# A change to a kernel

A Trainium2 kernel in Tile. Each change is traced through the code before it is run; then its result is given, and at the end why.

## The kernel

This version passes the check below.

~~~python
import math
from contextlib import ExitStack
import concourse.bass as bass
import concourse.tile as tile
from concourse import mybir
from concourse._compat import with_exitstack
from concourse.masks import make_identity
F32 = mybir.dt.float32
F32R = mybir.dt.float32r
BF16 = mybir.dt.bfloat16
AF = mybir.ActivationFunctionType
ALU = mybir.AluOpType
AX = mybir.AxisListType
P = 128
NHEADS = 16
DK = 8
NG = 4
HR = 32
NPC = 3
HV = 32
GROUPS = (3, 4, 4, 3, 2)
SPG = max(GROUPS)
BIG = 3.0e38
LEAD = 20
LN_EPS = 1e-5
DEN_MIN = 1e-9
JITTER2 = 0.02
@with_exitstack
def post_ln_layer(
    ctx: ExitStack,
    tc: tile.TileContext,
    x: bass.AP,
    wqT: bass.AP,
    bq: bass.AP,
    wkT: bass.AP,
    bk: bass.AP,
    wvT: bass.AP,
    bv: bass.AP,
    woT: bass.AP,
    bo: bass.AP,
    gateT: bass.AP,
    w1T: bass.AP,
    w2T: bass.AP,
    w3T: bass.AP,
    out: bass.AP,
):
    nc = tc.nc
    B, L, D = x.shape
    E, F = w1T.shape[1], w1T.shape[2]
    NT = L // P
    NFC = F // P
    SCALE = 1.0 / math.sqrt(DK)
    assert D == P and L == 512 and NT == 4
    const = ctx.enter_context(tc.tile_pool(name="const", bufs=1))
    work = ctx.enter_context(tc.tile_pool(name="work", bufs=2))
    small = ctx.enter_context(tc.tile_pool(name="small", bufs=2))
    ps = ctx.enter_context(tc.tile_pool(name="ps", bufs=1, space=bass.MemoryType.PSUM))
    group = ctx.enter_context(tc.tile_pool(name="group", bufs=3))
    dram = ctx.enter_context(tc.tile_pool(name="dram", bufs=2, space=bass.MemoryType.DRAM))
    banks = ps.tile([P, 8, 512], F32, name="banks")
    SCORES, MAXIMA, HIDDEN, ELSE, AV = 0, 2, 4, 6, 7
    freed = {k: 0 for k in range(AV)}
    held = []
    shared = [True]
    dealt = [0]
    def age(*ks):
        return min(dealt[0] - freed[k] if k in freed else -1 for k in ks)
    def take(k):
        del freed[k]
        return k
    def release(*ks):
        for k in ks:
            assert k not in freed
            freed[k] = dealt[0]
    def take_pair(home):
        if shared[0] and (home != HIDDEN or AV in freed):
            home = max((SCORES, MAXIMA, HIDDEN), key=lambda k: age(k, k + 1))
        k = home
        return take(k), take(k + 1)
    def pair(ks):
        return banks[:, ks[0] : ks[1] + 1, :]
    def one(dtype=F32):
        def worth(k):
            return age(k, k ^ 1) - 800 if k < ELSE else min(age(k), 800)
        k = max((k for k in sorted(freed) if shared[0] or k >= ELSE), key=worth)
        held.append(take(k))
        bank = banks[:, k, :]
        return bank if dtype == F32 else bank.bitcast(dtype)
    def mm(out, lhsT, rhs, start=True, stop=True):
        nc.tensor.matmul(out, lhsT, rhs, start=start, stop=stop)
        dealt[0] += 2 * rhs.shape[-1]
    class Counted:
        ISSUE = 150
        walked = 0
        def __getattr__(self, name):
            op = getattr(nc.vector, name)
            def counted(*args, **kwargs):
                wide = max(a[:].free_size() for a in args if hasattr(a, "shape"))
                self.walked += wide + self.ISSUE
                return op(*args, **kwargs)
            return counted
    dve = Counted()
    def turned(out, src, identity):
        nc.tensor.transpose(out, src, identity)
        dealt[0] += P
    ident = const.tile([P, P], F32, name="ident")
    make_identity(nc, ident)
    xts = {}
    def load_x(b):
        xt = work.tile([P, NT, D], F32, tag="xt", name=f"xt{b}", bufs=3)
        nc.sync.dma_start(xt, x[b].rearrange("(p t) d -> p t d", t=NT))
        xts[b] = xt
    load_x(0)
    dense = const.tile([P, 4, D], F32, name="dense")
    for i, w in enumerate((wqT, wkT, wvT, woT)):
        nc.sync.dma_start(dense[:, i, :], w)
    gate = const.tile([P, E], F32, name="gate")
    nc.sync.dma_start(gate, gateT)
    bvb = const.tile([P, D], F32, name="bvb")
    nc.sync.dma_start(bvb, bv.partition_broadcast(P))
    bob = const.tile([P, D], F32, name="bob")
    nc.sync.dma_start(bob, bo.partition_broadcast(P))
    bqk = const.tile([P, 2], F32, name="bqk")
    for i, bias in enumerate((bq, bk)):
        nc.sync.dma_start(bqk[:, i : i + 1], bias.rearrange("(d o) -> d o", o=1))
    NOPS = 3
    qts, kts, mts = [], [], []
    for i in range(NOPS):
        qts.append(const.tile([P, 2, L], F32R, name=f"qt{i}"))
        kts.append(const.tile([P, 2, L], F32R, name=f"kt{i}"))
        mts.append(const.tile([P, 2, L], BF16, name=f"mt{i}"))
    ones_b = const.tile([P, P], BF16, name="ones_b")
    nc.gpsimd.memset(ones_b, 1.0)
    ident_b = const.tile([P, P], BF16, name="ident_b")
    dve.tensor_copy(ident_b, ident)
    keymask = const.tile([P, 1], F32, name="keymask")
    dve.memset(keymask, 1.0)
    dve.memset(keymask[0:1, :], 0.0)
    vaugs = []
    for i in range(2):
        va = const.tile([P, NT, NHEADS, HV], F32, name=f"vaug{i}")
        nc.gpsimd.memset(va, 0.0)
        nc.gpsimd.memset(va[:, :, :, 16:18], 2.0)
        dve.tensor_scalar(
            va[:, 0, :, 17:18], va[:, 0, :, 17:18], keymask, None, ALU.mult
        )
        vaugs.append(va)
    revidx = const.tile([P, E], F32, name="revidx")
    for e in range(E):
        dve.memset(revidx[:, e : e + 1], float(E - e))
    mhalf = const.tile([P, NT], F32, name="mhalf")
    dve.memset(mhalf, -0.5)
    WROW = 2 * F + NFC * D
    wcat = dram.tile([E * P, WROW], F32, name="wcat")
    def concat_weights():
        rows = wcat.rearrange("(e p) c -> p e c", p=P)
        nc.sync.dma_start(rows[:, :, 0:F], w1T)
        nc.sync.dma_start(rows[:, :, F : 2 * F], w3T)
        nc.sync.dma_start(rows[:, :, 2 * F : WROW], w2T.rearrange("p e c d -> p e (c d)"))
    def tiles_of(cap):
        return 2 * cap // P + E - 1
    CAP = SPG * L
    JT = CAP // P
    KT = tiles_of(CAP)
    before = const.tile([P, P], F32, name="before")
    nc.gpsimd.memset(before, 1.0)
    nc.gpsimd.affine_select(
        before, before, pattern=[[1, P]], compare_op=ALU.is_gt, fill=0.0, base=0,
        channel_multiplier=-1,
    )
    zeros = const.tile([P, 512], F32, name="zeros")
    nc.gpsimd.memset(zeros, 0.0)
    ones = const.tile([P, P], F32, name="ones")
    nc.gpsimd.memset(ones, 1.0)
    ones8 = const.tile([P, E], F32, name="ones8")
    dve.memset(ones8, 1.0)
    zero8 = const.tile([P, E], F32, name="zero8")
    dve.memset(zero8, 0.0)
    edge = const.tile([P, JT], F32, name="edge")
    for j in range(JT):
        dve.memset(edge[:, j : j + 1], float(j * P))
    kidx = const.tile([P, KT], F32, name="kidx")
    for k in range(KT):
        dve.memset(kidx[:, k : k + 1], float(k))
    pidx_i = const.tile([P, 1], mybir.dt.int32, name="pidx_i")
    nc.gpsimd.iota(pidx_i, pattern=[[0, 1]], base=0, channel_multiplier=1)
    pidx = const.tile([P, 1], F32, name="pidx")
    dve.tensor_copy(pidx, pidx_i)
    def transposed(dst, src_tiles):
        for t, s in enumerate(src_tiles):
            turned(dst[:, t * P : (t + 1) * P], s, ident)
    def layernorm(dst, z, tag):
        st = small.tile([P, NT, 6], F32, tag="lnst", name=f"lnst{tag}")
        mv = small.tile([P, NT, 2], F32, tag="lnmv", name=f"lnmv{tag}")
        for t in range(NT):
            dve.bn_stats(st[:, t, :], z[:, t, :])
            if t % 2 == 1:
                yield None
        for t in range(NT):
            dve.bn_aggr(mv[:, t, :], st[:, t, :])
        rs = small.tile([P, NT], F32, tag="lnrs", name=f"lnrs{tag}")
        dve.tensor_scalar_add(rs, mv[:, :, 1], LN_EPS)
        nc.gpsimd.tensor_tensor(rs, rs, mhalf, ALU.pow)
        yield None
        yield None
        off = small.tile([P, NT], F32, tag="lnoff", name=f"lnoff{tag}")
        dve.scalar_tensor_tensor(off, mv[:, :, 0], -1.0, rs, ALU.mult, ALU.mult)
        for t in range(NT):
            nc.scalar.activation(
                dst[:, t, :], z[:, t, :], AF.Identity, bias=off[:, t : t + 1],
                scale=rs[:, t : t + 1],
            )
    ONE = "one"
    PAIR = "pair"
    TURN = "turn"
    NOW = "now"
    SCORE = 680
    qkrows, xTs, vas, xbs, nms, oTs = {}, {}, {}, {}, {}, {}
    def project(b):
        xt = xts[b]
        yield ONE
        pt = one()
        transposed(pt, [xt[:, t, :] for t in range(NT)])
        xT = work.tile([P, L], F32, tag="xT", name=f"xT{b}", bufs=3)
        nc.scalar.copy(xT, pt)
        xTs[b] = xT
        qkrows[b] = [
            dram.tile([NHEADS, HR, L], F32, tag=f"{n}row", name=f"{n}row{b}") for n in "qk"
        ]
        for i, rows in enumerate(qkrows[b]):
            yield ONE
            qk = one()
            mm(qk, dense[:, i, :], xT)
            hi = work.tile([P, L], F32R, tag=f"hi{i}", name=f"hi{i}_{b}", bufs=1)
            nc.scalar.activation(hi, qk, AF.Identity, bias=bqk[:, i : i + 1])
            lo = work.tile([P, L], F32R, tag=f"lo{i}", name=f"lo{i}_{b}", bufs=1)
            dve.scalar_tensor_tensor(
                lo, qk, bqk[:, i : i + 1], hi.bitcast(F32), ALU.add, ALU.subtract
            )
            for r, src in enumerate(((hi, lo, lo, hi), (hi, lo, hi, lo))[i]):
                nc.sync.dma_start(rows[:, DK * r : DK * r + DK, :], src.bitcast(F32))
    def values(b):
        yield ONE
        xt, xT = xts.pop(b), xTs.pop(b)
        xb = work.tile([P, NT, D], F32, tag="xb", name=f"xb{b}", bufs=3)
        nc.gpsimd.tensor_tensor(
            xb, xt, bob.unsqueeze(1).to_broadcast([P, NT, D]), ALU.add
        )
        va = vaugs[b % 2]
        pv = one()
        for t in range(NT):
            mm(pv[:, t * D : (t + 1) * D], xT[:, t * P : (t + 1) * P], dense[:, 2, :])
        dve.tensor_tensor(
            va[:, :, :, 0:DK],
            pv.rearrange("p (t h d) -> p t h d", t=NT, d=DK),
            bvb.rearrange("p (h d) -> p h d", d=DK).unsqueeze(1).to_broadcast([P, NT, NHEADS, DK]),
            ALU.add,
        )
        nc.gpsimd.tensor_copy(va[:, 1:NT, :, DK : 2 * DK], va[:, 1:NT, :, 0:DK])
        dve.tensor_scalar(
            va[:, 0, :, DK : 2 * DK], va[:, 0, :, 0:DK], keymask, None, ALU.mult
        )
        xbs[b], vas[b] = xb, va
    def operands(b, half):
        return tuple(o[(2 * b + half) % NOPS] for o in (qts, kts, mts))
    def load_operands(b, half):
        for o, rows in zip(operands(b, half), qkrows[b]):
            nc.sync.dma_start(
                o.bitcast(F32),
                rows[8 * half : 8 * half + 8, :, :].rearrange("(s j) r l -> (j r) s l", j=4),
            )
    def maxima(b, n):
        half, s, t, m = n // 16, n // 8 % 2, n // 2 % 4, 1 - n % 2
        qt, kt, _ = operands(b, half)
        if n % 16 == 0:
            nms[b, half] = small.tile([P, NT, 2, 4], F32, tag="nm", name=f"nm{b}_{half}")
        ks = take_pair(MAXIMA)
        pm = pair(ks)
        for u in range(2):
            at = slice(HR * (2 * m + u), HR * (2 * m + u + 1))
            nc.tensor.matmul(
                pm[:, u, :], qt[at, s, t * P : (t + 1) * P], kt[at, s, :], start=True, stop=True
            )
        dealt[0] += SCORE // 2
        return ks, nms[b, half][:, t, s, 2 * m : 2 * m + 2]
    def reduce_maxima(ks, nm):
        dve.tensor_reduce(nm, pair(ks), AX.X, ALU.max, negate=True)
        release(*ks)
    def put_maxima(b, half):
        yield NOW
        nm = nms.pop((b, half)).rearrange("p t s j -> p t j s")
        pc = small.tile([P, NT, 4, NPC, 2], BF16, tag="pc", name=f"pc{b}_{half}")
        for r in range(NPC):
            dve.tensor_copy(pc[:, :, :, r, :], nm)
            if r < NPC - 1:
                rest = small.tile([P, NT, 4, 2], F32, tag="rest", name=f"rest{b}_{half}_{r}")
                dve.tensor_tensor(rest, nm, pc[:, :, :, r, :], ALU.subtract)
                nm = rest
        yield ONE
        n = 8 * NPC
        pm = one(BF16)
        for t in range(NT):
            turned(
                pm[0:n, t * P : (t + 1) * P],
                pc[:, t, :, :, :].rearrange("p j r s -> p (j r s)"), ident_b,
            )
        mT = work.tile([n, L], BF16, tag="mT", name=f"mT{b}_{half}", bufs=1)
        nc.scalar.copy(mT, pm[0:n, 0:L])
        mt = operands(b, half)[2]
        for j in range(4):
            nc.sync.dma_start(
                mt[HR * j : HR * j + NPC, :, :], mT[2 * NPC * j : 2 * NPC * (j + 1), :]
            )
    exs = {}
    def scores(b, n):
        g, c, m = n // 8, n // 2 % 4, n % 2
        qt, kt, mt = operands(b, g // 2)
        ks = take_pair(SCORES)
        pc = pair(ks)
        for first in (True, False):
            for u in range(2):
                at = HR * (2 * m + u)
                if first:
                    nc.tensor.matmul(
                        pc[:, u, :], ones_b[at : at + NPC, :], mt[at : at + NPC, g % 2, :],
                        start=True, stop=False,
                    )
                else:
                    nc.tensor.matmul(
                        pc[:, u, :], kt[at : at + HR, g % 2, c * P : (c + 1) * P],
                        qt[at : at + HR, g % 2, :], start=False, stop=True,
                    )
            if first:
                yield
        dealt[0] += SCORE // 2
        yield ks
    def exponentials(b, n, ks):
        ex = work.tile([P, 2, L], F32, tag="ex", name=f"ex{b}_{n}", bufs=4)
        nc.scalar.activation(ex, pair(ks), AF.Exp, scale=SCALE)
        release(*ks)
        exs[b, n] = ex
    def weighted(b, n):
        g, c = n // 8, n // 2 % 4
        av, ex = banks[:, AV, :], (exs.pop((b, n)), exs.pop((b, n + 1)))
        for j in range(4):
            nc.tensor.matmul(
                av[32 * j : 32 * j + 32, :], vas[b][:, c, 4 * g + j, :], ex[j // 2][:, j % 2, :],
                start=(c == 0), stop=(c == NT - 1),
            )
        dealt[0] += 2 * L
        if c == NT - 1:
            oT = work.tile([P, L], F32, tag="oT", name=f"oT{b}_{g}", bufs=5)
            nc.scalar.copy(oT, av)
            oTs[b, g] = oT
    def after_attention(b, grp):
        at = work.tile([P, NT, D], F32, tag="at", name=f"at{b}", bufs=1)
        aw = work.tile([P, NT, NHEADS, 18], F32, tag="aw", name=f"aw{b}", bufs=1)
        for t in range(NT):
            yield ONE
            po = one()
            transposed(po, [oTs[b, g][:, t * P : (t + 1) * P] for g in range(NG)])
            nc.scalar.copy(aw[:, t, :, :], po.rearrange("p (h r) -> p h r", r=HV)[:, :, 0:18])
        yield None
        n = NT * NHEADS
        heads = aw.rearrange("p t h r -> p (t h) r")
        dve.scalar_tensor_tensor(
            heads[:, :, 17], heads[:, :, 16], DEN_MIN, heads[:, :, 17], ALU.mult, ALU.max
        )
        den = small.tile([P, n, 2], F32, tag="den", name=f"den{b}")
        dve.reciprocal(den, heads[:, :, 16:18])
        yield None
        both = work.tile([P, n, 2, DK], F32, tag="both", name=f"both{b}", bufs=1)
        dve.tensor_tensor(
            both,
            heads[:, :, 0:16].rearrange("p h (s d) -> p h s d", d=DK),
            den.unsqueeze(3).to_broadcast([P, n, 2, DK]),
            ALU.mult,
        )
        nc.gpsimd.tensor_tensor(
            at.rearrange("p t (h d) -> p (t h) d", d=DK), both[:, :, 0, :], both[:, :, 1, :], ALU.add
        )
        yield None
        yield ONE
        pa = one()
        transposed(pa, [at[:, t, :] for t in range(NT)])
        aT = work.tile([P, L], F32, tag="aT", name=f"aT{b}", bufs=1)
        nc.scalar.copy(aT, pa)
        yield ONE
        pa = one()
        for t in range(NT):
            mm(pa[:, t * D : (t + 1) * D], aT[:, t * P : (t + 1) * P], dense[:, 3, :])
        z = work.tile([P, NT, D], F32, tag="z", name=f"z{b}")
        dve.tensor_tensor(
            z, pa.rearrange("p (t d) -> p t d", d=D), xbs.pop(b), ALU.add
        )
        yield None
        x1 = work.tile([P, NT, D], F32, tag="x1", name=f"x1_{b}")
        yield from layernorm(x1, z, f"a{b}")
        nc.sync.dma_start(grp.x1[b - grp.first], x1.rearrange("p t d -> p (t d)"))
        yield ONE
        px = one()
        transposed(px, [x1[:, t, :] for t in range(NT)])
        x1T = work.tile([P, L], F32, tag="x1T", name=f"x1T{b}", bufs=1)
        nc.scalar.copy(x1T, px)
        yield from route(b, x1, x1T, grp)
        if b == grp.first + grp.size - 1:
            yield None
            yield from plan(grp)
            ready.append(grp)
    class Group:
        def __init__(self, g):
            self.g, self.size, self.first = g, GROUPS[g], sum(GROUPS[:g])
            self.cap = self.size * L
            self.tiles = tiles_of(self.cap)
            self.puts = f"puts{g}"
            self.xg = xgs[g % 2][0 : E * self.cap, :]
            self.yg = dram.tile([KT * P, D], F32, tag="yg", name=f"yg{g}")[0 : self.tiles * P, :]
            self.x1 = dram.tile([SPG, P, NT * D], F32, tag="x1d", name=f"x1d{g}", bufs=3)
            self.wts = group.tile([P, SPG, 2, NT], F32, tag="wts", name=f"wts{g}")
            self.rank = group.tile([P, SPG, 2, NT], F32, tag="rk", name=f"rk{g}")
            self.oh = group.tile([P, SPG, 2 * NT, E], F32, tag="oh", name=f"oh{g}")
            self.count = zero8
            self.last = False
    xgs = []
    for i in range(2):
        xgs.append(dram.tile([E * CAP, D], F32, name=f"xg{i}", bufs=1))
    CLEARS = 8
    def clear(i, part):
        rows = E * CAP // CLEARS
        wide = rows * D // P
        nc.sync.dma_start(
            xgs[i][part * rows : (part + 1) * rows, :]
            .rearrange("(p r) d -> p (r d)", p=P).rearrange("p (n c) -> p n c", c=512),
            zeros.unsqueeze(1).to_broadcast([P, wide // 512, 512]),
        )
    def route(b, x1, x1T, grp):
        i = b - grp.first
        yield ONE
        pg = one()
        for t in range(NT):
            mm(pg[:, t * E : (t + 1) * E], x1T[:, t * P : (t + 1) * P], gate)
        lg = small.tile([P, 2, NT, E], F32, tag="lg", name=f"lg{b}")
        nc.scalar.copy(lg[:, 0, :, :], pg[:, 0 : NT * E].rearrange("p (t e) -> p t e", e=E))
        mx = small.tile([P, 2, NT], F32, tag="mx", name=f"mx{b}")
        oh = grp.oh[:, i, :, :].rearrange("p (s t) e -> p s t e", s=2)
        ix = small.tile([P, 2, NT], F32, tag="ix", name=f"ix{b}")
        wide = [P, NT, E]
        for s in range(2):
            yield None
            if s == 1:
                dve.scalar_tensor_tensor(
                    lg[:, 1, :, :], oh[:, 0, :, :], -BIG, lg[:, 0, :, :], ALU.mult, ALU.add
                )
            dve.tensor_reduce(mx[:, s, :], lg[:, s, :, :], AX.X, ALU.max)
            eq = small.tile(wide, F32, tag="eq", name=f"eq{b}_{s}")
            dve.tensor_tensor(
                eq, lg[:, s, :, :], mx[:, s, :].unsqueeze(2).to_broadcast(wide), ALU.is_equal
            )
            dve.tensor_tensor(eq, eq, revidx.unsqueeze(1).to_broadcast(wide), ALU.mult)
            dve.tensor_reduce(ix[:, s, :], eq, AX.X, ALU.max)
            dve.tensor_tensor(
                oh[:, s, :, :], eq, ix[:, s, :].unsqueeze(2).to_broadcast(wide), ALU.is_equal
            )
        yield None
        ab = small.tile(wide, F32, tag="ab", name=f"ab{b}")
        dve.scalar_tensor_tensor(
            ab, lg[:, 0, :, :], -1.0, lg[:, 0, :, :], ALU.mult, ALU.max
        )
        fac = small.tile([P, 2, NT, E], F32, tag="fac", name=f"fac{b}")
        for s in range(2):
            dve.tensor_tensor(
                fac[:, s, :, :], ab, mx[:, s, :].unsqueeze(2).to_broadcast(wide), ALU.max
            )
        yield None
        dif = small.tile([P, 2 * NT, E], F32, tag="dif", name=f"dif{b}")
        dve.tensor_tensor(
            dif,
            mx.rearrange("p s t -> p (s t)").unsqueeze(2).to_broadcast([P, 2 * NT, E]),
            lg.rearrange("p s t e -> p (s t) e"),
            ALU.subtract,
        )
        keep = small.tile([P, 2 * NT, E], F32, tag="keep", name=f"keep{b}")
        dve.scalar_tensor_tensor(
            keep, fac.rearrange("p s t e -> p (s t) e"), JITTER2, dif, ALU.mult, ALU.is_ge
        )
        ez = small.tile([P, 2 * NT, E], F32, tag="ez", name=f"ez{b}")
        nc.scalar.activation(ez, dif, AF.Exp, scale=-1.0)
        yield None
        dve.tensor_tensor(ez, ez, keep, ALU.mult)
        sm = small.tile([P, 2 * NT], F32, tag="sm", name=f"sm{b}")
        dve.tensor_reduce(sm, ez, AX.X, ALU.add)
        dve.reciprocal(sm, sm)
        dve.scalar_tensor_tensor(
            ez, oh.rearrange("p s t e -> p (s t) e"), 0.5,
            sm.unsqueeze(2).to_broadcast([P, 2 * NT, E]), ALU.mult, ALU.mult,
        )
        dve.tensor_reduce(
            grp.wts[:, i, :, :], ez.rearrange("p (s t) e -> p s t e", s=2), AX.X, ALU.add
        )
        sel = small.tile(wide, F32, tag="sel", name=f"sel{b}")
        dve.tensor_tensor(sel, oh[:, 0, :, :], oh[:, 1, :, :], ALU.add)
        yield ONE
        flat = sel.rearrange("p t e -> p (t e)")
        n = NT * E
        pk = one()
        mm(pk[:, 0:n], before, flat)
        mm(pk[:, n : 2 * n], ones, flat)
        pre = small.tile([P, 2, NT, E], F32, tag="pre", name=f"pre{b}")
        nc.scalar.copy(pre, pk[:, 0 : 2 * n].rearrange("p (s t e) -> p s t e", s=2, e=E))
        yield None
        rank = small.tile([P, NT + 1, E], F32, tag="rank", name=f"rank{b}")
        dve.tensor_copy(rank[:, 0, :], grp.count)
        for t in range(NT):
            dve.tensor_tensor(
                rank[:, t + 1, :], rank[:, t, :], pre[:, 1, t, :], ALU.add
            )
        grp.count = rank[:, NT, :]
        full = small.tile(wide, F32, tag="full", name=f"full{b}")
        dve.tensor_tensor(
            full, rank[:, 0:NT, :], pre[:, 0, :, :], ALU.add
        )
        yield None
        own = small.tile([P, 2, NT, E], F32, tag="own", name=f"own{b}")
        for s in range(2):
            dve.tensor_tensor(own[:, s, :, :], oh[:, s, :, :], full, ALU.mult)
        dve.tensor_reduce(grp.rank[:, i, :, :], own, AX.X, ALU.add)
        slot = small.tile([P, 2, NT], F32, tag="slot", name=f"slot{b}")
        dve.tensor_scalar(
            slot, ix, -float(grp.cap), float(E * grp.cap), ALU.mult, ALU.add
        )
        sloti = small.tile([P, 2, NT], mybir.dt.int32, tag="sloti", name=f"sloti{b}")
        dve.tensor_tensor(sloti, slot, grp.rank[:, i, :, :], ALU.add)
        for t in range(NT):
            yield None
            for s in range(2):
                put = nc.gpsimd.indirect_dma_start(
                    out=grp.xg, out_offset=bass.IndirectOffsetOnAxis(ap=sloti[:, s, t : t + 1], axis=0),
                    in_=x1[:, t, :], in_offset=None,
                    bounds_check=E * grp.cap - 1, oob_is_err=True,
                )
                tc.declare_no_dep(put.ins, group=grp.puts, reason="rows of different tokens")
                tc.add_to_no_dep_group(grp.puts, put.ins)
    def plan(grp):
        g, I32 = grp.g, mybir.dt.int32
        JT, KT = grp.cap // P, grp.tiles
        full = small.tile([P, E, JT], F32, tag="pl_full", name=f"pl_full{g}")
        dve.tensor_tensor(
            full, grp.count.unsqueeze(2).to_broadcast([P, E, JT]),
            edge[:, 0:JT].unsqueeze(1).to_broadcast([P, E, JT]), ALU.is_gt,
        )
        num = small.tile([P, E], F32, tag="pl_num", name=f"pl_num{g}")
        dve.tensor_reduce(num, full, AX.X, ALU.add)
        end = small.tile([P, E], F32, tag="pl_end", name=f"pl_end{g}")
        dve.tensor_tensor_scan(end, ones8, num, 0.0, ALU.mult, ALU.add)
        yield None
        past = small.tile([P, KT, E], F32, tag="pl_past", name=f"pl_past{g}")
        wide = [P, KT, E]
        dve.tensor_tensor(
            past, kidx[:, 0:KT].unsqueeze(2).to_broadcast(wide), end.unsqueeze(1).to_broadcast(wide), ALU.is_ge
        )
        ek = small.tile([P, KT], F32, tag="pl_ek", name=f"pl_ek{g}")
        dve.tensor_reduce(ek, past, AX.X, ALU.add)
        dve.tensor_tensor(past, past, num.unsqueeze(1).to_broadcast(wide), ALU.mult)
        jk = small.tile([P, KT], F32, tag="pl_jk", name=f"pl_jk{g}")
        dve.tensor_reduce(jk, past, AX.X, ALU.add)
        dve.tensor_tensor(jk, kidx[:, 0:KT], jk, ALU.subtract)
        yield None
        dve.tensor_scalar_min(ek, ek, float(E - 1))
        dve.tensor_scalar_min(jk, jk, float(JT - 1))
        grp.wrow = group.tile([P, KT], I32, tag="wrow", name=f"wrow{g}")
        dve.tensor_scalar(grp.wrow, ek, float(P), pidx, ALU.mult, ALU.add)
        dve.tensor_scalar(jk, jk, float(P), pidx, ALU.mult, ALU.add)
        grp.xrow = group.tile([P, KT], I32, tag="xrow", name=f"xrow{g}")
        dve.scalar_tensor_tensor(grp.xrow, ek, float(grp.cap), jk, ALU.mult, ALU.add)
        first = small.tile([P, E], F32, tag="pl_first", name=f"pl_first{g}")
        dve.tensor_tensor(first, end, num, ALU.subtract)
        dve.tensor_scalar_mul(first, first, float(P))
        n = grp.size * 2 * NT
        yield None
        base = small.tile([P, n, E], F32, tag="pl_base", name=f"pl_base{g}")
        dve.tensor_tensor(
            base, grp.oh[:, 0 : grp.size, :, :].rearrange("p i q e -> p (i q) e"),
            first.unsqueeze(1).to_broadcast([P, n, E]), ALU.mult,
        )
        back = small.tile([P, n], F32, tag="pl_back", name=f"pl_back{g}")
        dve.tensor_reduce(back, base, AX.X, ALU.add)
        grp.yrow = group.tile([P, SPG, 2, NT], I32, tag="yrow", name=f"yrow{g}")
        dve.tensor_tensor(
            grp.yrow[:, 0 : grp.size, :, :].rearrange("p i s t -> p (i s t)"), back,
            grp.rank[:, 0 : grp.size, :, :].rearrange("p i s t -> p (i s t)"), ALU.add,
        )
    def fetch(grp, k):
        g = grp.g
        ws = work.tile([P, WROW], F32, tag="ws", name=f"ws{g}_{k}", bufs=6)
        nc.gpsimd.indirect_dma_start(
            out=ws, out_offset=None, in_=wcat,
            in_offset=bass.IndirectOffsetOnAxis(ap=grp.wrow[:, k : k + 1], axis=0),
            bounds_check=E * P - 1, oob_is_err=True,
        )
        xs = work.tile([P, D], F32, tag="xs", name=f"xs{g}_{k}", bufs=3)
        nc.gpsimd.indirect_dma_start(
            out=xs, out_offset=None, in_=grp.xg,
            in_offset=bass.IndirectOffsetOnAxis(ap=grp.xrow[:, k : k + 1], axis=0),
            bounds_check=E * grp.cap - 1, oob_is_err=True,
        )
        return ws, xs
    def experts(grp):
        g, KT = grp.g, grp.tiles
        got, xsTs, hTs = {}, {}, {}
        def up(k, s, ks):
            for c in range(NFC):
                if c == NFC // 2:
                    yield None
                f = s * F + c * P
                mm(banks[:, ks[s], c * P : (c + 1) * P], got[k][0][:, f : f + P], xsTs[k])
        def activate(k, ks):
            th = work.tile([P, 512], F32, tag="th", name=f"th{g}_{k}", bufs=2)
            nc.scalar.activation(th, banks[:, ks[0], :], AF.Tanh, scale=0.5)
            hT = work.tile([P, 512], F32, tag="hT", name=f"hT{g}_{k}", bufs=3)
            def before():
                dve.scalar_tensor_tensor(th, th, 1.0, banks[:, ks[0], :], ALU.add, ALU.mult)
                release(ks[0])
            def beside():
                dve.tensor_tensor(hT, th, banks[:, ks[1], :], ALU.mult)
                release(ks[1])
                hTs[k] = hT
            late.append(before)
            return beside
        def down_and_turn(j, k):
            pt = one()
            yx = work.tile([P, 2, D], F32, tag="yx", name=f"yx{g}_{k}", bufs=4)
            lo, hi = 0 if j >= 0 else 1, 2 if k < KT else 1
            if k < KT:
                turned(pt[:, D : 2 * D], got[k][1], ident)
                xsTs[k] = yx[:, 1, :]
            if j >= 0:
                while j not in hTs:
                    late.pop(0)()
                ws, hT = got.pop(j)[0], hTs.pop(j)
                for c in range(NFC):
                    mm(
                        pt[:, 0:D], hT[:, c * P : (c + 1) * P],
                        ws[:, 2 * F + c * D : 2 * F + (c + 1) * D],
                        start=(c == 0), stop=(c == NFC - 1),
                    )
            nc.scalar.copy(
                yx[:, lo:hi, :], pt[:, lo * D : hi * D].rearrange("p (s d) -> p s d", d=D)
            )
            if j >= 0:
                nc.sync.dma_start(grp.yg[j * P : (j + 1) * P, :], yx[:, 0, :])
        for k in range(AHEAD):
            got[k] = fetch(grp, k)
        for _ in range(WAIT):
            yield TURN
        yield ONE
        down_and_turn(-1, 0)
        for k in range(KT + 2):
            grp.last = k >= KT - 1
            if k < KT:
                yield PAIR
                ks = take_pair(HIDDEN)
                yield from up(k, 0, ks)
                beside = activate(k, ks)
            if k > 1 or k + 1 < KT:
                yield ONE
                down_and_turn(k - 2, k + 1)
            if k < KT:
                yield None
                yield from up(k, 1, ks)
                late.append(beside)
                if k + AHEAD < KT:
                    got[k + AHEAD] = fetch(grp, k + AHEAD)
    def finish(grp, i):
        b = grp.first + i
        yield None
        yt = work.tile([P, 2, NT, D], F32, tag="yt", name=f"yt{b}", bufs=1)
        for t in range(NT):
            yield None
            for s in range(2):
                nc.gpsimd.indirect_dma_start(
                    out=yt[:, s, t, :], out_offset=None, in_=grp.yg,
                    in_offset=bass.IndirectOffsetOnAxis(ap=grp.yrow[:, i, s, t : t + 1], axis=0),
                    bounds_check=grp.tiles * P - 1, oob_is_err=True,
                )
        for _ in range(spare[0]):
            yield None
        xr = work.tile([P, NT, D], F32, tag="xr", name=f"xr{b}", bufs=1)
        nc.sync.dma_start(xr.rearrange("p t d -> p (t d)"), grp.x1[i])
        z = work.tile([P, NT, D], F32, tag="z", name=f"z2_{b}")
        for t in range(NT):
            w = grp.wts[:, i, :, t : t + 1]
            dve.scalar_tensor_tensor(
                z[:, t, :], yt[:, 0, t, :], w[:, 0, :], xr[:, t, :], ALU.mult, ALU.add
            )
            dve.scalar_tensor_tensor(
                z[:, t, :], yt[:, 1, t, :], w[:, 1, :], z[:, t, :], ALU.mult, ALU.add
            )
            if t % 2 == 1:
                yield None
        y = work.tile([P, NT, D], F32, tag="y", name=f"y{b}", bufs=1)
        yield from layernorm(y, z, f"f{b}")
        nc.sync.dma_start(out[b].rearrange("(p t) d -> p t d", t=NT), y)
    ready, finishing, late = [], [], []
    spare = [3]
    UNITS = 32
    FULL = 2400
    EASE = 2300
    PATIENCE = 3
    WAIT = 8
    AHEAD = 3
    CHAIN = 32
    BASE = 1450
    TILE = 12 * 2 * P + P
    grps, active, begun, finals, running = {}, [], {}, [], []
    class Steps:
        def __init__(self, gen):
            self.gen, self.last = gen, None
            self.more()
        def of(self, grp):
            self.grp, self.left = grp, grp.tiles * TILE
            after = grp.first + grp.size + (GROUPS[grp.g + 1] if grp.g + 1 < len(GROUPS) else 0)
            self.until = UNITS * after + CHAIN + WAIT - 2
            return self
        def more(self):
            self.need = next(self.gen, "end")
            while held:
                release(held.pop())
            return self.need != "end"
    def start(turn, gen):
        begun.setdefault(turn, []).append(gen)
    def call(f, *args):
        yield None
        f(*args)
    for b in range(B):
        at = UNITS * b
        if b > 0:
            start(at - UNITS + 5, call(load_operands, b, 0))
            start(at - UNITS + 20, call(load_operands, b, 1))
            start(at - UNITS + 3, values(b))
        if b > 1:
            start(at - 2 * UNITS + 8, call(load_x, b))
            start(at - 2 * UNITS + 22, project(b))
    start(-LEAD + 1, call(load_x, 1))
    start(-LEAD + 4, project(1))
    start(-LEAD + 8, values(0))
    for part in range(CLEARS):
        start(-8 + 5 * part, call(clear, 0, part))
        start(2 * UNITS + 8 * part, call(clear, 1, part))
    start(UNITS + 16, call(concat_weights))
    def everything():
        for gen in (project(0),):
            gen = Steps(gen)
            while gen.more():
                pass
        for half in range(2):
            load_operands(0, half)
        turn, last_final, carry, served = -LEAD, -UNITS, 0, dve.walked
        end = UNITS * B
        while turn < end + 2 or active or running or finishing or ready or late:
            b, n = divmod(turn, UNITS)
            now, ahead = 0 <= turn < end, turn + LEAD < end
            if turn == end + 2:
                release(AV)
            before_turn = dealt[0]
            served = min(served + EASE, dve.walked)
            shared[0] = turn >= end + 2 or all(gen.need == TURN for gen in running)
            if now:
                unit = scores(b, n)
                next(unit)
            if ahead:
                pm = maxima(*divmod(turn + LEAD, UNITS))
            if now:
                exponentials(b, n, next(unit))
            if ahead:
                reduce_maxima(*pm)
                if (turn + LEAD) % 16 == 15:
                    gen = put_maxima((turn + LEAD) // UNITS, (turn + LEAD) % UNITS // 16)
                    active.insert(0, Steps(gen))
            while late:
                late.pop(0)()
            active.extend(Steps(gen) for gen in begun.pop(turn, []))
            if n == 2 and 0 < b <= B:
                g = next(g for g in range(len(GROUPS)) if b <= sum(GROUPS[: g + 1]))
                if g not in grps:
                    grps[g] = Group(g)
                active.append(Steps(after_attention(b - 1, grps[g])))
            if finishing and (turn - last_final >= UNITS - 10 or turn >= end):
                if not any(gen in active for gen in finals):
                    finals.append(Steps(finishing.pop(0)))
                    active.append(finals[-1])
                    last_final = turn
            if ready and all(gen.grp.last for gen in running) and len(running) < 2:
                grp = ready.pop(0)
                running.append(Steps(experts(grp)).of(grp))
            gen = next((gen for gen in active if gen.need == ONE), None)
            order = [gen] if gen else []
            order += [gen for gen in active if gen.need != ONE]
            for gen in order:
                if gen.last is None:
                    gen.last = turn
                if gen.need in (ONE, NOW) or dve.walked - served < FULL or turn - gen.last > PATIENCE:
                    gen.last = turn
                    if not gen.more():
                        active.remove(gen)
            if n % 2 == 1 and 1 < turn <= end + 1:
                weighted(*divmod(turn - 3, UNITS))
            for gen in running:
                if gen.need == TURN:
                    gen.more()
            if running:
                gen = running[0]
                goal = gen.left / max(gen.until - turn, 1)
                if turn >= end and gen.grp.g == len(GROUPS) - 1:
                    goal = TILE // 2
                    spare[0] = 6 if finishing else 0
                elif turn < end:
                    goal += BASE
                carry += goal
            else:
                carry = 0
            while running and dealt[0] - before_turn < carry:
                gen, at = running[0], dealt[0]
                if gen.need == TURN:
                    break
                if gen.need == PAIR and (not shared[0] or len(freed) < 6):
                    while late:
                        late.pop(0)()
                if not gen.more():
                    running.pop(0)
                    finishing.extend(finish(gen.grp, i) for i in range(gen.grp.size))
                gen.left -= dealt[0] - at
            carry = max(-600, min(600, carry - dealt[0] + before_turn))
            turn += 1
    with tc.manual_schedule(
        engines={mybir.EngineType.PE, mybir.EngineType.DVE, mybir.EngineType.Activation}
    ):
        everything()
def kernel(**inputs):
    import numpy as np
    import concourse.bacc as bacc
    from concourse.bass_utils import run_bass_kernel_spmd
    def lay(a, *perm):
        a = np.asarray(a)
        return np.ascontiguousarray(a.transpose(perm) if perm else a)
    g = {k: np.asarray(v) for k, v in inputs.items()}
    E, F, D = g["L0_ffn_w1"].shape
    laid = {
        "x": lay(g["L0_attn_x"]),
        "wqT": lay(g["L0_attn_Wq"], 1, 0), "bq": lay(g["L0_attn_bq"]),
        "wkT": lay(g["L0_attn_Wk"], 1, 0), "bk": lay(g["L0_attn_bk"]),
        "wvT": lay(g["L0_attn_Wv"], 1, 0), "bv": lay(g["L0_attn_bv"]),
        "woT": lay(g["L0_attn_Wo"], 1, 0), "bo": lay(g["L0_attn_bo"]),
        "gateT": lay(g["L0_ffn_gate_w"], 1, 0),
        "w1T": lay(g["L0_ffn_w1"], 2, 0, 1),
        "w2T": lay(g["L0_ffn_w2"].reshape(E, D, F // P, P), 3, 0, 2, 1),
        "w3T": lay(g["L0_ffn_w3"], 2, 0, 1),
    }
    nc = bacc.Bacc("TRN2", target_bir_lowering=False, num_devices=1)
    arrays, args = {}, []
    for name, a in laid.items():
        arrays[f"in_{name}"] = a
        args.append(
            nc.dram_tensor(f"in_{name}", a.shape, mybir.dt.from_np(a.dtype), kind="ExternalInput").ap()
        )
    args.append(nc.dram_tensor("out_0", laid["x"].shape, F32, kind="ExternalOutput").ap())
    with tile.TileContext(nc) as tc:
        post_ln_layer(tc, *args)
    r = run_bass_kernel_spmd(nc, [arrays], core_ids=[0])
    return r.results[0]["out_0"]
~~~

## The check

Each version is built for the chip and then run in the instruction-level simulator with its race detector on. The run must end, and the outputs must be finite and agree with the reference within bounds. A version can fail by a data race, a semaphore race, a deadlock, NaN or inf, wrong values, a read of memory that it has not written, or a refusal by the build. The simulator fills memory that was never written with NaN and refuses most reads of bytes that still belong to an earlier tile. Tile gives a tile its slot at its first write; tiles of one tag take their slots in the order in which the code first writes them, while other ready work may be reordered; a deadlock over slots is found when the kernel is built.

## Change 1, to the kernel above

~~~diff
--- before.py
+++ after.py
@@ -214,6 +214,7 @@
     PAIR = "pair"
     TURN = "turn"
     NOW = "now"
+    POOL = "pool"
     SCORE = 680
     qkrows, xTs, vas, xbs, nms, oTs = {}, {}, {}, {}, {}, {}
     def project(b):
@@ -531,8 +532,8 @@
         sloti = small.tile([P, 2, NT], mybir.dt.int32, tag="sloti", name=f"sloti{b}")
         dve.tensor_tensor(sloti, slot, grp.rank[:, i, :, :], ALU.add)
         for t in range(NT):
-            yield None
             for s in range(2):
+                yield POOL
                 put = nc.gpsimd.indirect_dma_start(
                     out=grp.xg, out_offset=bass.IndirectOffsetOnAxis(ap=sloti[:, s, t : t + 1], axis=0),
                     in_=x1[:, t, :], in_offset=None,
@@ -567,11 +568,11 @@
         yield None
         dve.tensor_scalar_min(ek, ek, float(E - 1))
         dve.tensor_scalar_min(jk, jk, float(JT - 1))
-        grp.wrow = group.tile([P, KT], I32, tag="wrow", name=f"wrow{g}")
-        dve.tensor_scalar(grp.wrow, ek, float(P), pidx, ALU.mult, ALU.add)
-        dve.tensor_scalar(jk, jk, float(P), pidx, ALU.mult, ALU.add)
-        grp.xrow = group.tile([P, KT], I32, tag="xrow", name=f"xrow{g}")
-        dve.scalar_tensor_tensor(grp.xrow, ek, float(grp.cap), jk, ALU.mult, ALU.add)
+        grp.rows = group.tile([P, 2 * KT], I32, tag="rows", name=f"rows{g}")
+        rows = grp.rows.rearrange("p (k s) -> p k s", s=2)
+        dve.tensor_scalar_mul(rows[:, :, 0], ek, float(P))
+        dve.tensor_scalar_mul(jk, jk, float(P))
+        dve.scalar_tensor_tensor(rows[:, :, 1], ek, float(grp.cap), jk, ALU.mult, ALU.add)
         first = small.tile([P, E], F32, tag="pl_first", name=f"pl_first{g}")
         dve.tensor_tensor(first, end, num, ALU.subtract)
         dve.tensor_scalar_mul(first, first, float(P))
@@ -589,20 +590,28 @@
             grp.yrow[:, 0 : grp.size, :, :].rearrange("p i s t -> p (i s t)"), back,
             grp.rank[:, 0 : grp.size, :, :].rearrange("p i s t -> p (i s t)"), ALU.add,
         )
+    FETCHES = 4
     def fetch(grp, k):
         g = grp.g
         ws = work.tile([P, WROW], F32, tag="ws", name=f"ws{g}_{k}", bufs=6)
-        nc.gpsimd.indirect_dma_start(
-            out=ws, out_offset=None, in_=wcat,
-            in_offset=bass.IndirectOffsetOnAxis(ap=grp.wrow[:, k : k + 1], axis=0),
-            bounds_check=E * P - 1, oob_is_err=True,
-        )
+        if k % FETCHES == 0:
+            why = "plan() clamps both"
+            n = min(2 * FETCHES, 2 * (grp.tiles - k))
+            _, at = nc.values_load_multi_w_load_instructions(
+                grp.rows[0:1, 2 * k : 2 * k + n], engines=[mybir.EngineType.SP], min_val=0,
+                max_val=E * CAP, skip_runtime_bounds_check_because=why,
+            )
+            grp.at = [
+                nc.s_assert_within(
+                    r, 0, (E * grp.cap - P) if i % 2 else (E - 1) * P,
+                    skip_runtime_bounds_check_because=why,
+                )
+                for i, r in enumerate(at)
+            ]
+        wat, xat = grp.at[k % FETCHES * 2 : k % FETCHES * 2 + 2]
+        nc.sync.dma_start(ws, wcat[bass.ds(wat, P), :])
         xs = work.tile([P, D], F32, tag="xs", name=f"xs{g}_{k}", bufs=3)
-        nc.gpsimd.indirect_dma_start(
-            out=xs, out_offset=None, in_=grp.xg,
-            in_offset=bass.IndirectOffsetOnAxis(ap=grp.xrow[:, k : k + 1], axis=0),
-            bounds_check=E * grp.cap - 1, oob_is_err=True,
-        )
+        nc.sync.dma_start(xs, grp.xg[bass.ds(xat, P), :])
         return ws, xs
     def experts(grp):
         g, KT = grp.g, grp.tiles
@@ -675,8 +684,8 @@
         yield None
         yt = work.tile([P, 2, NT, D], F32, tag="yt", name=f"yt{b}", bufs=1)
         for t in range(NT):
-            yield None
             for s in range(2):
+                yield POOL
                 nc.gpsimd.indirect_dma_start(
                     out=yt[:, s, t, :], out_offset=None, in_=grp.yg,
                     in_offset=bass.IndirectOffsetOnAxis(ap=grp.yrow[:, i, s, t : t + 1], axis=0),
@@ -795,11 +804,14 @@
             gen = next((gen for gen in active if gen.need == ONE), None)
             order = [gen] if gen else []
             order += [gen for gen in active if gen.need != ONE]
+            put = None
             for gen in order:
+                if gen.need == POOL and put and not (turn >= end and put == gen):
+                    continue
                 if gen.last is None:
                     gen.last = turn
-                if gen.need in (ONE, NOW) or dve.walked - served < FULL or turn - gen.last > PATIENCE:
-                    gen.last = turn
+                if gen.need in (ONE, NOW, POOL) or dve.walked - served < FULL or turn >= end or turn - gen.last > PATIENCE:
+                    gen.last, put = turn, gen if gen.need == POOL else put
                     if not gen.more():
                         active.remove(gen)
             if n % 2 == 1 and 1 < turn <= end + 1:
~~~

### Trace

1. The diff, hunk by hunk.
- Hunk 1 adds the marker `POOL`; no buffer.
- Hunk 2, `route`: one yield before each of the 8 scatters instead of one per pair; touches the lifetime of tags `sloti`, `x1`, `rank`.
- Hunk 3, `plan`: `wrow` and `xrow` become one int32 tile `grp.rows` [P, 2*KT], tag `rows`, without `pidx`.
- Hunk 4, `fetch`: the indirect gathers become SP register loads from `grp.rows[0:1, ...]` and two `nc.sync.dma_start` with `bass.ds` offsets into `wcat` and `grp.xg`; tags `ws` (6), `xs` (3).
- Hunk 5, `finish`: one yield per gather into `yt`.
- Hunk 6, turn loop: one `POOL` step per turn; from `turn >= end` the DVE backlog no longer holds a step.

2. Values in `rows`. With B = 16 (sum of `GROUPS`), end = 512. E is not printed; `ones8` suggests 8, which gives tiles 31, 39, 39, 31, 23 for caps 1536, 2048, 2048, 1536, 1024. Is partition 0 alone enough? `grp.count` comes from `mm(pk[:, n : 2 * n], ones, flat)`, the same on all partitions, so `ek` and `jk` are too. The old index `ek*P + p` over p = 0..127 is the slice `wcat[ek*P : ek*P+P]`. The largest x offset in group 0 is 7*1536 + 11*128 = 12160 = `E * grp.cap - P`. `jk` is k minus the tiles of passed experts, never negative. The same rows are fetched as before.

3. Index arithmetic in `fetch`, group 0. k = 0 loads columns 0:8, k = 1 takes `grp.at[2:4]`, k = 4 reloads columns 8:16. At k = 28, n = min(8, 6) = 6, columns 56:62 of 62; k = 30 takes `grp.at[4:6]`. Group 4 ends at k = 20 with columns 40:46 of 46. `fetch` runs in ascending k and `grp.at` is per group. Even entries get the weight bound, odd ones the x bound, as `plan` interleaves them. Both interleaved halves are written in `plan` before `ready.append(grp)`, so the load has a writer under that name.

4. Operand legality. The DVE writes int32 to SBUF at stride 2, element aligned, values below 2^24. The DMAs are plain float32 copies on SP, with no cast. The bodies of `values_load_multi_w_load_instructions` and `s_assert_within` are left out, and the Trainium skill does not say how many registers SP has. At most 8 values are loaded per call.

5. Ordering of the new reads of `xg` and `wcat`. The `declare_no_dep` group holds the scatters only, so the reads in `fetch` stay tracked. In program order `plan(grp)` follows the last sequence's scatters; step 7 checks the earlier sequences. The next user of `xgs[g % 2]` is group g+2. Group 2 first scatters near turn 32*8+2+31 = 289, while `until` of group 0 is 32*7+38 = 262. `concat_weights` is traced at turn 48, before any `fetch`.

6. New length of `after_attention`, started at turn s = 32(b+1)+2. `Steps.__init__` reaches the first `ONE`, and the first step falls in turn s. The yields in order: 4 `ONE`, 3 None, `ONE` (8th), `ONE` (9th), None, four in `layernorm` (11 to 14), `ONE` for `px` (15), then `route`: `ONE` (16), None ×5 (17 to 21), `ONE` (22), None ×2 (23, 24), `POOL` ×8 (25 to 32). The j-th step runs at turn s+j-1 at the earliest, so the last scatter is traced at s+31 or later; before the change it was s+27. The next sequence starts at s+32. Only one `ONE` is served per turn, DVE backlog holds None steps, and `finish` now competes with 8 `POOL` steps, so the tail overlaps the next sequence by some turns. Does the overlap break a tag?

7. Tags under overlap. The scatters of b read `x1` and `sloti`, both with 2 slots. Sequence b+1 writes its `x1` at step 14 and `sloti` at step 24 into the other slot; b+2 comes 32 turns later. The single-slot tags `at`, `aw`, `both`, `aT`, `x1T` are last read by step 16. A lag of b is not handed on in full: b+1 sits later in `active` but its first 24 steps are not `POOL`. Two routes cannot swap: b precedes b+1 in `active`, and the first `POOL` generator wins the turn. So the scatters of b are all traced before those of b+1, and so before `plan`. `grp.count = rank[:, NT, :]` is set at step 23 of b and read at step 23 of b+1, in order.

8. The `rank` slot and `plan`. `plan` reads `grp.count` of the last sequence about step 33; `rank` has 2 slots and b+2 writes 50 turns later. No wait cycle forms there.

9. The loop condition. `gen.last, put = turn, gen if gen.need == POOL else put` is evaluated before `gen.more()`, so `put` marks the generator that steps. Each generator is in `order` once, so `put == gen` is never true at the test; it is harmless. A skipped generator stays in `active`, and one `POOL` step is always served, so the loop ends. Two finishes never overlap: `if not any(gen in active for gen in finals)` guards `yt`, `xr`, `y`.

10. Delay of `finish` against group tags. `wts`, `rk`, `oh`, `x1d` have `bufs=3`, `yg` has `bufs=2`. Finishes of group 0 start near turn 262 to 264. Each has 1+8+3+2+4 = 18 yields, plus up to 8 turns lost to `route`, so about 22 to 30 turns apart; the third ends near turn 345 to 355. Group 3 first writes `x1d` at step 14 of b = 11: 32*12+2+13 = 399. `yg2` is first written after `plan` of group 2, past 32*11+2+35+8 = 397. The four finishes of group 1 start near `until` = 390 and end near 500 to 510. Group 4 writes `x1d` at 32*15+2+13 = 495 at the earliest, which looks tight. The last finish reads `grp.x1[i]` at its step 12, about 390+3*26+12 = 480, and with 30-turn spacing about 492; `wts` is read in the next two steps, while group 4 writes `wts` at step 21, turn 502. `yg3` is written past 32*14+2+43 = 493, after the last gathers from `yg1` near 477 to 489. The margins are small but positive, and the exact turns depend on `dve.walked`, which was not summed here.

11. SP neighbours. The slot waits of `ws` and `xs` are now those of SP's DMAs. `xs` k+3 is traced at the end of trip k and needs the slot of `xs` k, read by the transpose in trip k-1. With two groups running, old `xs` tiles are all transposed once `grp.last` is set at k = KT-1; old `ws` live then: at most KT-3 to KT-1, plus 3 new, makes 6. Every releasing reader is traced earlier, and none depends on a later SP instruction. No cycle closes.

12. Weighing. The data fetched is unchanged, and no fault is certain on the printed lines. The riskiest new access is the register-addressed read of `grp.xg`, kept in range by `tensor_scalar_min(ek, ...)` and `tensor_scalar_min(jk, ...)` and ordered behind `plan`. The remaining risks are a slot deadlock from the narrow margins of step 10, then a refusal of the register loads by the build. The forecast is that the version passes.

Verdict before the run: it passes the check (chance of passing: 70 in 100).

### Result

The version deadlocked.

~~~text
DeadlockException: Deadlock detected!
Tile xr7_14360 (needed by I-14361, InstDMACopy from kernel.py::697) is waiting for a slot of tag 'xr' of pool 'work' (bufs=1); all of that tag's slots are held by xr6_13525.
Tile yt7_13782 (needed by I-13815, InstDMACopy from kernel.py::689) is waiting for a slot of tag 'yt' of pool 'work' (bufs=1); all of that tag's slots are held by yt6_13072.
Tile wts4_12542 (needed by I-13140, InstTensorReduce from kernel.py::100) is waiting for a slot of tag 'wts' of pool 'group' (bufs=3); all of that tag's slots are held by wts1_2615, wts2_5902, wts3_9606.
Tile xs3_3_13254 (needed by I-13255, InstDMACopy from kernel.py::614) is waiting for a slot of tag 'xs' of pool 'work' (bufs=3); all of that tag's slots are held by xs3_0_13125, xs3_1_13129, xs3_2_13133.
If the tiles on a line above must be live at the same time, raise bufs= for their tag or give some of them another tag.
  line 878, in kernel: with tile.TileContext(nc) as tc:
~~~

## Trying a fix

`wts4` waits for a slot while `wts1`, `wts2` and `wts3` hold all three. The last readers of `wts1` are the `z2_6` operations in `finish` for b = 6. That call created `yt6` at 13072, before the waiting reduce I-13140, but `xr6` only at 13525, and its weighted sums follow `xr6`. The DVE keeps traced order, so the reduce blocks the reads that would free `wts1`; `xr7`, `yt7` and `xs3_3` wait behind it. The added `yield POOL` steps, eight per `finish`, made the finishes this late, so the margin in step 10 is negative. `wts` needs a fourth slot. `yg` may have the same weakness, since `yg2` is read until `finish` for b = 10, so it gets `bufs=3`. Spacing out gathers stays as intended.

~~~diff
--- before.py
+++ after.py
@@ -416,7 +416,7 @@
             self.puts = f"puts{g}"
             self.xg = xgs[g % 2][0 : E * self.cap, :]
-            self.yg = dram.tile([KT * P, D], F32, tag="yg", name=f"yg{g}")[0 : self.tiles * P, :]
+            self.yg = dram.tile([KT * P, D], F32, tag="yg", name=f"yg{g}", bufs=3)[0 : self.tiles * P, :]
             self.x1 = dram.tile([SPG, P, NT * D], F32, tag="x1d", name=f"x1d{g}", bufs=3)
-            self.wts = group.tile([P, SPG, 2, NT], F32, tag="wts", name=f"wts{g}")
+            self.wts = group.tile([P, SPG, 2, NT], F32, tag="wts", name=f"wts{g}", bufs=4)
             self.rank = group.tile([P, SPG, 2, NT], F32, tag="rk", name=f"rk{g}")
             self.oh = group.tile([P, SPG, 2 * NT, E], F32, tag="oh", name=f"oh{g}")
~~~

`wts4` can take the slot of `wts0`, whose finishes end long before, so the DVE reaches the reads of `wts1`. The cost is 128 bytes per partition of SBUF. A later deadlock in the tail, or a fault in the register-addressed loads that the build has not yet reached, could still show; both weigh less than the slot fault that is cured. Chance of passing: 77 in 100.

The patched version passed the check.

The passing run confirms that the slot deadlock is gone, in the check, not on a chip. The larger `wts` ring cures it and keeps the whole change for one more `wts` slot. The `yg` line was not tested alone, so its need is unproven; the message does not list `yg`, so "the same weakness" says too much. In `finish`, eight `yield POOL` took the place of four `yield None`, a net of four; that these steps by themselves made the finishes so late is inferred, since the turns were not printed. A fifth `wts` slot would remove the reuse altogether.

## Why change 1 failed

The deciding rule comes from the code and a skill page: `tc.manual_schedule` lists DVE, and the Trainium skill's "PSUM — Partial Sum Buffer" states that the VectorE queue is strictly first in, first out. A first write therefore cannot wait for a release queued behind it.

Before the change the same write and reads were protected only by timing: `finish` had 14 yields, now 18, and its gathers shared no limit of one `POOL` step per turn with the scatters of `route`.

On a chip. The build stops while the instructions are being ordered, so no program exists and nothing reaches a chip.

The trace in hindsight. Step 10 reached the right pair and closed it on an estimate: "about 22 to 30 turns apart", then "The margins are small but positive", while admitting that `dve.walked` "was not summed here". It assumed about one turn per yield. The printed condition `dve.walked - served < FULL ... or turn - gen.last > PATIENCE` can hold a `None` step for 4 turns, and `finish` has 10 of them, so one finish can take about 10*4+8+8 = 56 turns. The 14 `None` yields of the earlier `finish` have the same bound of 14*4 = 56, so the bound shows a risk and does not by itself predict the failure. By the step's own numbers the last `wts` read falls near turn 481 to 493 and the write at 502, so three earlier finishes share a margin of 9 to 21 turns; the step should have stayed open. It also took `until` = 390 as the start without checking.

Three smaller points: the first `wts` reads fall in the same step as the `xr` load, and the last in the next one. The `x1d` margin called tight was not what failed; the message does not list `x1d`. Step 5 gives 289 as the turn of group 2's first scatter, but that is the last scatter of b = 7; the first is step 25, at turn 258+24 = 282 or later, and nothing turned on it.

The second risk, the register loads, stands in the patched version and builds.

To carry over. When a change adds yields or throttles steps in a hand-paced schedule on an engine held in traced order, take each tag that rotates across groups and compare the latest possible turn of the old tile's last read with the earliest turn of the new tile's first write, counting every step the throttle can hold at its worst delay.
